# A change to a kernel

A Trainium2 kernel in raw Bass. Each change is traced through the code before it is run; then its result is given, and at the end why.

## The inputs

From the reference program:

~~~python
kernel_name = 'mk_seq_preln_d2_jaxref_r8_6b8b0d'
~~~

The reference program's inputs, by name, type and shape:

~~~text
L0_attn_x: float32 [4, 512, 128]
L0_attn_Wd_q_w: float32 [128, 64]
L0_attn_Wd_q_b: float32 [64]
L0_attn_Wu_q_w: float32 [64, 128]
L0_attn_Wu_q_b: float32 [128]
L0_attn_Wq_r_w: float32 [64, 128]
L0_attn_Wq_r_b: float32 [128]
L0_attn_Wk_r_w: float32 [128, 128]
L0_attn_Wk_r_b: float32 [128]
L0_attn_Wd_kv_w: float32 [128, 64]
L0_attn_Wd_kv_b: float32 [64]
L0_attn_Wu_k_w: float32 [64, 128]
L0_attn_Wu_k_b: float32 [128]
L0_attn_Wu_v_w: float32 [64, 128]
L0_attn_Wu_v_b: float32 [128]
L0_attn_Wo_w: float32 [128, 128]
L0_attn_Wo_b: float32 [128]
L0_ffn_Wqkv: float32 [6, 128, 3072]
L0_ffn_q_scale: float32 [6, 64]
L0_ffn_k_scale: float32 [6, 64]
L0_ffn_Wo: float32 [6, 1024, 128]
L0_ffn_ln_g: float32 [6, 128]
L0_ffn_ln_b: float32 [6, 128]
L0_ffn_W1: float32 [6, 128, 682]
L0_ffn_b1: float32 [6, 682]
L0_ffn_W2: float32 [6, 341, 128]
L0_ffn_b2: float32 [6, 128]
L1_attn_wq: float32 [128, 128]
L1_attn_bq: float32 [128]
L1_attn_wk: float32 [128, 128]
L1_attn_bk: float32 [128]
L1_attn_wv: float32 [128, 128]
L1_attn_bv: float32 [128]
L1_attn_wo: float32 [128, 128]
L1_attn_bo: float32 [128]
L1_ffn_gate_w: float32 [16, 128]
L1_ffn_w1: float32 [16, 128, 512]
L1_ffn_w2: float32 [16, 512, 128]
~~~

## The kernel

This version passes the check below. Parts that the changes do not touch are left out, as marked.

~~~python
from contextlib import ExitStack
import concourse.bass as bass
from concourse import mybir
import numpy as np
F32 = mybir.dt.float32
BF16 = mybir.dt.bfloat16
U32 = mybir.dt.uint32
I32 = mybir.dt.int32
ALU = mybir.AluOpType
ACT = mybir.ActivationFunctionType
AX = mybir.AxisListType
P = 128
BATCH, SEQ = 4, 512
TILES = SEQ // P
# ... lines 15 to 25 left out
DEPTH, LH, LD, WIN = 6, 16, 64, 32
PAIRS = LH // 2
INNER = LH * LD
# ... lines 29 to 36 left out
class Chain:
    def __init__(self, eng, sem, start):
        self.eng, self.sem, self.value = eng, sem, start
    def link(self, ins):
        ins.then_inc(self.sem, 1)
        self.value = self.value + 1
        self.eng.wait_ge(self.sem, self.value)
def build(nc, I, out):
    with ExitStack() as ctx:
        def sb(name, shape, dt=F32):
            return ctx.enter_context(nc.sbuf_tensor(name, shape, dt))
        def sem(name):
            return ctx.enter_context(nc.semaphore(name))
        bank = ctx.enter_context(nc.psum_tensor("bank", [P, 8, 512], F32))
        xT = sb("xT", [P, BATCH, SEQ])
        zT = sb("zT", [P, BATCH, SEQ])
# ... lines 53 to 60 left out
        rotC = sb("rotC", [P, TILES, 2 * LD])
        rotS = sb("rotS", [P, TILES, 2 * LD])
# ... lines 63 to 77 left out
        wqkv = sb("wqkv", [P, 3 * INNER])
        wol = sb("wol", [P, PAIRS, P])
        w1 = sb("w1", [P, 2 * FF])
        w2 = sb("w2", [P, 3, P])
        lb = sb("lb", [P, 10])
        qks = sb("qks", [P, 2, LD])
        rotCl = sb("rotCl", [P, TILES, 2 * LD])
        rotSl = sb("rotSl", [P, TILES, 2 * LD])
        xc = sb("xc", [P, SEQ])
        sqn = sb("sqn", [P, SEQ])
# ... lines 88 to 95 stand in the diff
        vD = vbuf[:, :].rearrange("p (w c r d) -> p w c r d", w=4, c=PAIRS, r=2)
        v2 = vbuf[:, :].rearrange("p (b w t) -> p b w t", b=2, w=4)
        big = sb("big", [P, 4, 2048])
        rotA, qn, sq, rotB = (big[:, j, :] for j in range(4))
        sc = sb("sc", [P, 4, 1024])
        mask_f = sc[:, 0, 0:768]
        oTl = sb("oTl", [P, PAIRS, SEQ])
# ... lines 103 to 108 stand in the diff
        qf, kf = gates[:, 2, :], hT[:, 2, :]
        parts = big[:, 0, :].bitcast(BF16).rearrange("p (a t) -> p a t", t=SEQ)
        nmp = big[:, 1, 0:512].rearrange("p (q c) -> p q c", c=P)
# ... lines 112 to 116 left out
        qst = oTl[:, :, :].bitcast(BF16).rearrange("p a (r t) -> p a r t", r=2)
        kst = vbuf[:, 0:2048].bitcast(BF16).rearrange("p (a t) -> p a t", t=SEQ)
# ... lines 119 to 138 left out
        ld_x, ld_c, ld_w = sem("ld_x"), sem("ld_c"), sem("ld_w")
        init, zeros_set, settled, masks_set = sem("init"), sem("zeros_set"), sem("settled"), sem("masks_set")
        x_tr, x_in = sem("x_tr"), sem("x_in")
        ln_mean, ln_c, ln_sq, ln_var, ln_r, ln_i, ln_out = (
            sem(n) for n in ("ln_mean", "ln_c", "ln_sq", "ln_var", "ln_r", "ln_i", "ln_out"))
        step_done = sem("step_done")
        a_lat, a_latc, a_q, a_k, a_v, a_vc = (sem(n) for n in ("a_lat", "a_latc", "a_q", "a_k", "a_v", "a_vc"))
        a_qf, a_kf, a_ch, a_ch1, a_rc = sem("a_qf"), sem("a_kf"), sem("a_ch"), sem("a_ch1"), sem("a_rc")
        a_sk, a_sq, a_ke, a_qe, a_qo, a_nm, a_tc, a_sm, a_me, a_mo = (
            sem(n) for n in ("a_sk", "a_sq", "a_ke", "a_qe", "a_qo", "a_nm", "a_tc", "a_sm", "a_me", "a_mo"))
        x_sum = sem("x_sum")
# ... lines 150 to 156 stand in the diff
        l_ra, l_yq, l_yk, l_tr, l_trc, l_s, l_e, l_p = (
            sem(n) for n in ("l_ra", "l_yq", "l_yk", "l_tr", "l_trc", "l_s", "l_e", "l_p"))
        l_pt, l_ptc, l_pv, l_on, l_ot, l_oc, l_wo, l_res, l_xf, l_fn = (
            sem(n) for n in ("l_pt", "l_ptc", "l_pv", "l_on", "l_ot", "l_oc", "l_wo", "l_res", "l_xf", "l_fn"))
        f_h, f_g, f_hd, f_y = sem("f_h"), sem("f_g"), sem("f_hd"), sem("f_y")
        m_lg, m_sh, m_ex, m_oh, m_cum, m_ch, m_idx = (
            sem(n) for n in ("m_lg", "m_sh", "m_ex", "m_oh", "m_cum", "m_ch", "m_idx"))
        m_tk, m_tkc, m_zero, m_sc, m_xd = (sem(n) for n in ("m_tk", "m_tkc", "m_zero", "m_sc", "m_xd"))
        m_w, m_yo = [[sem(f"{n}{j}") for j in range(2)] for n in ("m_w", "m_yo")]
        m_d, m_dc, m_h, m_hc, m_y, m_yc, m_g = (
            sem(n) for n in ("m_d", "m_dc", "m_h", "m_hc", "m_y", "m_yc", "m_g"))
        m_xo, m_fin, m_out = sem("m_xo"), sem("m_fin"), sem("m_out")
        block = ctx.enter_context(nc.Block())
        def settle(eng):
            eng.sem_inc(settled, 1)
        def ln_mean_of(pe, src, b0):
            pe.matmul(bank[:, b0, :], mean_w[:, :], src, start=True, stop=True).then_inc(ln_mean, 1)
        def ln_var_of(pe, k, b1):
            pe.wait_ge(ln_sq, k + 1)
            pe.matmul(bank[:, b1, :], mean_w[:, :], sqn[:, :], start=True, stop=True).then_inc(ln_var, 1)
        def ln_tensor(pe, k, src, b0, b1):
            ln_mean_of(pe, src, b0)
            ln_var_of(pe, k, b1)
        def ln_centre(dve, k, src, b0):
            dve.wait_ge(ln_mean, k + 1)
            dve.tensor_tensor(xc[:, :], src, bank[:, b0, :], ALU.subtract).then_inc(ln_c, 1)
        def ln_scale(dve, k, dst):
            dve.wait_ge(ln_r, k + 1)
            dve.reciprocal(sqn[:, :], rstd[:, :]).then_inc(ln_i, 1)
            dve.wait_ge(ln_i, k + 1)
            dve.tensor_tensor(dst, xc[:, :], sqn[:, :], ALU.mult).then_inc(ln_out, 1)
# ... lines 188 to 198 stand in the diff
            (packed_q[:, :, :], I["c_selq"]), (packed_k[:, :, :], I["c_selk"]), (packed_m[:, :], I["c_selm"]), (rotC[:, :, :], I["c_rotC"]), (rotS[:, :, :], I["c_rotS"]),
            (mask_f[:, 0:256], I["c_maskw"]), (mask_f[:, 256:768], I["c_maskr"]), (moe_c[:, :, :], I["c_moe"]),
            (upper[:, :], I["c_upper"]),
        ]
        def col(name):
            return I[name].rearrange("(p o) -> p o", o=1)
        gw = sb("gw", [P, NE])
        weight_loads = [
            (wdq[:, :], I["L0_attn_Wd_q_w"]), (wdkv[:, :], I["L0_attn_Wd_kv_w"]),
            (wuq[:, :], I["L0_attn_Wu_q_w"]), (wuk[:, :], I["L0_attn_Wu_k_w"]), (wuv[:, :], I["L0_attn_Wu_v_w"]),
            (wqr[:, 0, :], I["L0_attn_Wq_r_w"]), (wqr[:, 1, :], I["wqr_swapped"]),
# ... lines 210 to 220 left out
            (bias[:, 14:15], col("L1_attn_bv")), (bias[:, 15:16], col("L1_attn_bo")),
            (gw[:, :], I["gate_t"]),
        ]
# ... lines 224 to 230 stand in the diff
            sp.dma_start(big[:, 0, :].rearrange("p (a d) -> p a d", d=P), xrows).then_inc(ld_x, 16)
            for dst, src in const_loads + weight_loads:
                sp.dma_start(dst, src).then_inc(ld_c, 16)
            sp.wait_ge(zeros_set, 1)
            for j in range(5):
                sp.dma_start(disp[j * 512:(j + 1) * 512, :].rearrange("(p r) d -> p (r d)", r=4),
# ... lines 237 to 252 stand in the diff
                if not first:
                    sp.wait_ge(step_done, l * BATCH + LAYER0 + 1)
                sp.dma_start(w1[:, :], I["L0_ffn_W1"][l, :, :]).then_inc(ld_f, 16)
                sp.dma_start(w2[:, 0:2, :], I["L0_ffn_W2"][l, 0:256, :].rearrange("(a p) d -> p a d", p=P)).then_inc(ld_f, 16)
                sp.dma_start(w2[0:FCH[2][1], 2, :], I["L0_ffn_W2"][l, 256:FF, :]).then_inc(ld_f, 16)
                for j, name in enumerate(("L0_ffn_ln_g", "L0_ffn_ln_b", "L0_ffn_b2")):
                    sp.dma_start(lb[:, j:j + 1], I[name][l, :].rearrange("(p o) -> p o", o=1)).then_inc(ld_f, 16)
                for j in range(6):
                    c0, n = FCH[j % 3]
                    c0 += FF * (j // 3)
                    sp.dma_start(lb[0:n, 3 + j:4 + j], I["L0_ffn_b1"][l, c0:c0 + n].rearrange("(p o) -> p o", o=1)).then_inc(ld_f, 16)
# ... lines 264 to 266 left out
            sp.wait_ge(step_done, ATT1 + 1)
            for e in range(NE):
                if e >= 2:
                    sp.wait_ge(m_h, e - 1)
                    sp.wait_ge(m_y, e - 1)
                sp.dma_start(ew1[:, e % 2, :], I["L1_ffn_w1"][e]).then_inc(m_w[e % 2], 16)
                sp.dma_start(ew2[:, e % 2, :, :], I["L1_ffn_w2"][e].rearrange("(f p) d -> p f d", p=P)).then_inc(m_w[e % 2], 16)
            sp.wait_ge(m_fin, 4)
            sp.dma_start(out.rearrange("a (c p) d -> p (a c) d", p=P), fin).then_inc(m_out, 16)
            sp.wait_ge(m_out, 16)
# ... lines 277 to 284 stand in the diff
            def clear():
                pool.memset(nmp, 0.0).then_inc(a_clr, 1)
                pool.memset(va[:, :, :, AD + 1:], 0.0).then_inc(a_clr, 1)
                pool.memset(va[:, :, :, AD:AD + 1], 1.0).then_inc(a_clr, 1)
            clear()
            pool.wait_ge(step_done, LAYER0 + 1)
            pool.memset(vbuf[:, :], 0.0).then_inc(zeros_set, 1)
            pool.sem_inc(l_trs, 1)
            with pool.Fori(0, DEPTH) as l:
                pool.wait_ge(l_tab, l * 3 + 3)
                settle(pool)
                with pool.Fori(0, BATCH) as b:
                    for i in range(TILES):
                        T = (l * BATCH + b) * TILES + i
                        pool.wait_ge(l_qn, T + 1)
                        pool.wait_ge(l_trs, T + 1)
# ... lines 301 to 335 left out
        def _(pe):
# ... lines 337 to 451 left out
                    pe.matmul(bank[:, 5, :], wo[:, a, :], oT, start=True, stop=True).then_inc(a_wo, 1)
            attention(0)
            with pe.Fori(0, BATCH) as b:
# ... lines 455 to 506 stand in the diff
                    settle(pe)
                    for a in range(2):
                        pe.matmul(bank[:, 4 + a, :], maskw[:, min(i, 1), :], maskr[:, :], start=True, stop=False,
# ... lines 510 to 513 left out
                    settle(pe)
                    for c in range(PAIRS):
# ... lines 516 to 520 left out
                    m.then_inc(l_s, 1)
                def turn_p(i):
                    T = it * TILES + i
                    pe.wait_ge(l_p, T + 1)
# ... lines 525 to 527 left out
                def weigh(i):
                    T = it * TILES + i
                    pe.wait_ge(l_vc, 8 * T + 8)
                    pe.wait_ge(l_ptc, T + 1)
                    pe.wait_ge(l_e, T + 1)
                    settle(pe)
                    for c in range(PAIRS):
                        for w in range(4):
                            m = pe.matmul(bank[32 * w:32 * w + 32, 4 + c // 4, (c % 4) * P:(c % 4 + 1) * P],
                                          sc[:, 3, c * P + w * WIN:c * P + (w + 1) * WIN], vD[:, w, c, :, :],
                                          start=True, stop=True, tile_position=(0, 32 * w))
                    m.then_inc(l_pv, 1)
# ... lines 540 to 587 stand in the diff
                    c0, n = FCH[j]
                    pe.matmul(bank[0:n, 2 * j, :], w1[:, FF + c0:FF + c0 + n], xn[:, :], start=True, stop=True).then_inc(f_h, 1)
                    pe.matmul(bank[0:n, 2 * j + 1, :], w1[:, c0:c0 + n], xn[:, :], start=True, stop=True).then_inc(f_h, 1)
            def ffn_in_last(it):
                c0, n = FCH[2]
                pe.wait_ge(f_hd, 3 * it + 1)
                pe.matmul(bank[0:n, 0, :], w1[:, FF + c0:FF + c0 + n], xn[:, :], start=True, stop=True).then_inc(f_h, 1)
# ... lines 595 to 621 stand in the diff
                k = MOE0 + b
                pe.wait_ge(step_done, k + 1)
                ln_tensor(pe, k, xT[:, b, :], 0, 1)
            pe.wait_ge(step_done, MOE0 + BATCH + 1)
            zf = zT[:, :, :].rearrange("p b t -> p (b t)")
# ... lines 627 to 633 left out
            pe.wait_ge(zeros_set, 4)
# ... lines 635 to 672 left out
        def _(act):
# ... lines 674 to 714 left out
            for b in range(BATCH):
                act.wait_ge(x_tr, b + 1)
                act.activation(xT[:, b, :], bank[:, b, :], ACT.Copy).then_inc(x_in, 1)
            act.wait_ge(ld_c, LOADED)
            act.wait_ge(init, 5)
            attention(0)
# ... lines 721 to 774 stand in the diff
            def shift_half(it, b):
                act.wait_ge(l_res, it + 1)
                settle(act)
                act.activation(xf[0:64, :], zT[0:64, b, :], ACT.Copy).then_inc(l_xf, 1)
            def gate(it, j):
# ... lines 780 to 799 stand in the diff
                ln_scalar(act, MOE0 + b, 1)
            act.wait_ge(m_tk, 1)
            for q in range(4):
                act.activation(xtok[:, 4 * q:4 * q + 4, :], bank[:, 3 + q, :].rearrange("p (a d) -> p a d", d=P), ACT.Copy).then_inc(m_tkc, 1)
# ... lines 804 to 818 left out
        def _(dve):
            NEWTON = 2 + 3 * 3
            def inverse_root(ch, out, s):
                u = small[:, 5, :]
                ch.link(dve.tensor_scalar(s, s, 1e-24, None, ALU.max))
                ch.link(dve.tensor_scalar(out.bitcast(I32), s.bitcast(I32), -0.5, float(0x5F3759DF), ALU.mult, ALU.add))
                for _ in range(3):
                    ch.link(dve.scalar_tensor_tensor(out=u, in0=s, scalar=-0.5, in1=out, op0=ALU.mult, op1=ALU.mult))
                    ch.link(dve.tensor_tensor(u, u, out, ALU.mult))
                    ch.link(dve.scalar_tensor_tensor(out=out, in0=u, scalar=1.5, in1=out, op0=ALU.add, op1=ALU.mult))
            def attention(a):
                base = ATT1 if a else 0
                with dve.Fori(0, BATCH) as b:
# ... lines 832 to 896 left out
                    dve.scalar_tensor_tensor(out=xT[:, b, :], in0=bank[:, 5, :], scalar=bias[:, 9 + 6 * a:10 + 6 * a],
                                             in1=xT[:, b, :], op0=ALU.add, op1=ALU.add).then_inc(step_done, 1)
# ... lines 899 to 902 left out
            dve.wait_ge(init, 5)
            dve.wait_ge(masks_set, 2)
            dve.memset(tick[:, :], 0.0).then_inc(step_done, 1)
            attention(0)
            with dve.Fori(0, BATCH) as b:
                k = SEED + b
                dve.wait_ge(step_done, k + 1)
                ln_vector(dve, k, xT[:, b, :], zT[:, b, :], 0, 1)
                dve.wait_ge(ln_out, k + 1)
# ... lines 912 to 1001 stand in the diff
                dve.tensor_scalar(xn[:, :], sqn[:, :], lb[:, 0:1], lb[:, 1:2], ALU.mult, ALU.add).then_inc(l_fn, 1)
            def hidden(it, j):
                n = FCH[j][1]
                dve.wait_ge(f_h, 6 * it + 2 * j + 2)
                dve.wait_ge(f_g, 3 * it + j + 1)
                dve.scalar_tensor_tensor(out=hT[0:n, j, :], in0=bank[0:n, 2 * (j % 2) + 1, :], scalar=lb[0:n, 3 + j:4 + j],
# ... lines 1008 to 1041 stand in the diff
            dve.wait_ge(x_sum, BATCH)
            attention(1)
            with dve.Fori(0, BATCH) as b:
                k = MOE0 + b
                dve.wait_ge(step_done, k + 1)
                ln_vector(dve, k, xT[:, b, :], zT[:, b, :], 0, 1)
                dve.wait_ge(ln_out, k + 1)
                dve.memset(tick[:, :], 0.0).then_inc(step_done, 1)
# ... lines 1050 to 1095 left out
            for q in range(4):
                dve.wait_ge(m_xo, q + 1)
                dve.wait_ge(m_g, 16 * NT)
                for i in range(4 * q, 4 * q + 4):
                    last = dve.scalar_tensor_tensor(out=fin[:, i, :], in0=gat[:, i, :], scalar=wgt[:, i:i + 1],
# ... lines 1101 to 1189 left out
~~~

## The check

Each version is built for the chip and then run in the instruction-level simulator with its race detector on. The run must end, and the outputs must be finite and agree with the reference within bounds. A version can fail by a data race, a semaphore race, a deadlock, NaN or inf, wrong values, a read of memory that it has not written, or a refusal by the build. The simulator fills memory that was never written with NaN and refuses most reads of bytes that still belong to an earlier tile.

## Change 1, to the kernel above

~~~diff
--- before.py
+++ after.py
@@ -88,8 +88,7 @@
         xn = xc
         tick = sb("tick", [P, 1])
         eps = sb("eps", [P, 1])
-        xs = sb("xs", [P, WIN + SEQ])
-        xf = sb("xf", [P, SEQ])
+        xs = sb("xs", [P, 2, WIN + SEQ])
         kD = sb("kD", [P, 2, PAIRS, 2, WIN + P])
         qT = sb("qT", [P, 2, PAIRS, P])
         vbuf = sb("vbuf", [P, 4096])
@@ -103,6 +102,7 @@
         small = sb("small", [P, 8, 32])
         gates = sb("gates", [P, 3, SEQ])
         rstd = gates[:, 2, :]
+        xf = gates[:, 0, :]
         hT = sb("hT", [P, 3, SEQ])
         cq, ckv = hT[0:64, 0, :], hT[0:64, 1, :]
         tA, tB = gates[:, 0, :], gates[:, 1, :]
@@ -150,7 +150,7 @@
         a_clr, a_s, a_mx, a_t, a_st, a_p, a_pv, a_oc, a_ob = (
             sem(n) for n in ("a_clr", "a_s", "a_mx", "a_t", "a_st", "a_p", "a_pv", "a_oc", "a_ob"))
         a_on, a_ot, a_otc, a_wo = sem("a_on"), sem("a_ot"), sem("a_otc"), sem("a_wo")
-        ld_qkv, ld_f = sem("ld_qkv"), sem("ld_f")
+        ld_s, ld_qk, ld_v, ld_f = sem("ld_s"), sem("ld_qk"), sem("ld_v"), sem("ld_f")
         l_chr, l_chs, l_tab, l_kh, l_trs = sem("l_chr"), sem("l_chs"), sem("l_tab"), sem("l_kh"), sem("l_trs")
         l_xs, l_qk, l_v, l_sq, l_vc, l_qn, l_rb = (
             sem(n) for n in ("l_xs", "l_qk", "l_v", "l_sq", "l_vc", "l_qn", "l_rb"))
@@ -188,11 +188,15 @@
         def ln_vector(dve, k, src, dst, b0, b1):
             ln_centre(dve, k, src, b0)
             ln_scale(dve, k, dst)
-        def ln_scalar(act, k, b1):
+        def ln_squares(act, k):
             act.wait_ge(ln_c, k + 1)
             act.activation(sqn[:, :], xc[:, :], ACT.Square).then_inc(ln_sq, 1)
+        def ln_root(act, k, b1):
             act.wait_ge(ln_var, k + 1)
             act.activation(rstd[:, :], bank[:, b1, :], ACT.Sqrt, bias=eps[:, 0:1]).then_inc(ln_r, 1)
+        def ln_scalar(act, k, b1):
+            ln_squares(act, k)
+            ln_root(act, k, b1)
         const_loads = [
             (mean_w[:, :], I["c_mean"]), (ropeC[:, :, :], I["c_ropeC"]), (ropeS[:, :, :], I["c_ropeS"]),
             (onesrow[:, :], I["c_onesrow"]),
@@ -224,7 +228,7 @@
         xrows = I["L0_attn_x"].rearrange("a (c p) d -> p (a c) d", p=P)
         LOADED = 16 * (len(const_loads) + len(weight_loads))
         SEED, LAYER0, ATT1, MOE0 = BATCH, 2 * BATCH, (2 + DEPTH) * BATCH, (3 + DEPTH) * BATCH
-        LDQ, LDF = 3 * 16, 13 * 16
+        LDF = 13 * 16
         @block.sync
         def _(sp):
             sp.dma_start(ident[:, :], I["c_ident"]).then_inc(ld_x, 16)
@@ -237,16 +241,18 @@
                              oTl[:, 0, :]).then_inc(m_zero, 16)
             def load_layer(l, first):
                 if not first:
-                    sp.wait_ge(l_v, l * (4 * TILES * BATCH))
-                    settle(sp)
-                    sp.wait_ge(l_qk, l * (TILES * BATCH))
-                    settle(sp)
-                sp.dma_start(wqkv[:, :], I["L0_ffn_Wqkv"][l, :, :]).then_inc(ld_qkv, 16)
-                if not first:
                     sp.wait_ge(l_tab, l * 3)
                     settle(sp)
                 for j, name in enumerate(("L0_ffn_q_scale", "L0_ffn_k_scale")):
-                    sp.dma_start(qks[:, j, :], I[name][l, :].rearrange("(o d) -> o d", o=1).broadcast_to([P, LD])).then_inc(ld_qkv, 16)
+                    sp.dma_start(qks[:, j, :], I[name][l, :].rearrange("(o d) -> o d", o=1).broadcast_to([P, LD])).then_inc(ld_s, 16)
+                if not first:
+                    sp.wait_ge(l_qk, l * (TILES * BATCH))
+                    settle(sp)
+                sp.dma_start(wqkv[:, 0:2 * INNER], I["L0_ffn_Wqkv"][l, :, 0:2 * INNER]).then_inc(ld_qk, 16)
+                if not first:
+                    sp.wait_ge(l_v, l * (4 * TILES * BATCH))
+                    settle(sp)
+                sp.dma_start(wqkv[:, 2 * INNER:], I["L0_ffn_Wqkv"][l, :, 2 * INNER:]).then_inc(ld_v, 16)
                 if not first:
                     sp.wait_ge(l_wo, l * BATCH)
                 sp.dma_start(wol[:, :, :], I["L0_ffn_Wo"][l, :, :].rearrange("(a p) d -> p a d", p=P)).then_inc(ld_f, 16)
@@ -277,8 +283,8 @@
         @block.gpsimd
         def _(pool):
             pool.memset(oTl[:, :, :], 0.0).then_inc(zeros_set, 1)
-            pool.memset(xs[:, 0:WIN + 1], 0.0).then_inc(init, 1)
-            pool.memset(xf[:, 0:1], 0.0).then_inc(init, 1)
+            pool.memset(xs[:, 0, 0:WIN + 1], 0.0).then_inc(init, 1)
+            pool.memset(xs[:, 1, 0:WIN + 1], 0.0).then_inc(init, 1)
             pool.memset(kD[:, 0, :, :, :], 0.0).then_inc(init, 1)
             pool.memset(kD[:, 1, :, :, :], 0.0).then_inc(init, 1)
             pool.memset(eps[:, :], EPS).then_inc(init, 1)
@@ -455,52 +461,65 @@
                 k = SEED + b
                 pe.wait_ge(step_done, k + 1)
                 ln_tensor(pe, k, xT[:, b, :], 0, 1)
-            def tiles(l, b, tail):
+            def project_qk(it, b, i, tail):
+                T = it * TILES + i
+                x = xs[:, (b + i // TILES) % 2, :]
+                if i == TILES:
+                    pe.wait_ge(l_xs, 2 * it + 4)
+                    if b == BATCH - 1:
+                        pe.wait_ge(ld_qk, it * 4 + 20)
+                if not (b == 0 and i == 0):
+                    pe.wait_ge(l_qn, T)
+                if tail and i == 2:
+                    pe.wait_ge(l_res, it)
+                if tail and i == 3:
+                    pe.wait_ge(ln_r, LAYER0 + it)
+                if tail and i >= 4:
+                    pe.wait_ge(f_hd, 3 * it + i - 5)
+                s = WIN + (i % TILES) * P
+                for c in range(4):
+                    m = pe.matmul(bank[:, c, :], x[:, s:s + P],
+                                  wqkv[:, c * 512:(c + 1) * 512], start=True, stop=True)
+                m.then_inc(l_qk, 1)
+            def project_v(it, b, i, tail):
+                T = it * TILES + i
+                x = xs[:, (b + i // TILES) % 2, :]
+                wv = wqkv[:, 2 * INNER:].rearrange("p (a r d) -> p r a d", r=2, d=LD)
+                if i == TILES and b == BATCH - 1:
+                    pe.wait_ge(ld_v, it * 4 + 20)
+                if i >= 1:
+                    pe.wait_ge(l_ptc, T)
+                for w in range(4):
+                    if tail and w == 1 and i == 1:
+                        pe.wait_ge(ln_c, LAYER0 + it)
+                    if tail and w == 1 and i == TILES:
+                        pe.wait_ge(step_done, LAYER0 + it + 1)
+                    if w >= 2:
+                        pe.wait_ge(l_vc, 8 * T + 2 * (w - 1))
+                    s = (i % TILES) * P + w * WIN
+                    for r in range(2):
+                        m = pe.matmul(bank[64 * r:64 * r + 64, 6 + w % 2, :], x[:, s:s + 2 * WIN],
+                                      wv[:, r, :, :], start=True, stop=True)
+                    m.then_inc(l_v, 1)
+            def tiles(l, b, tail, follow):
                 it = l * BATCH + b
-                def project_qk(i):
+                def turn_qk(i):
                     T = it * TILES + i
                     if i >= 1 or tail:
-                        pe.wait_ge(l_qn, T)
-                    if tail and i == 3:
-                        pe.wait_ge(f_hd, 3 * it - 1)
-                    for c in range(4):
-                        m = pe.matmul(bank[:, c, :], xs[:, WIN + i * P:WIN + (i + 1) * P],
-                                      wqkv[:, c * 512:(c + 1) * 512], start=True, stop=True)
-                    m.then_inc(l_qk, 1)
-                def project_v(i):
-                    T = it * TILES + i
-                    wv = wqkv[:, 2 * INNER:].rearrange("p (a r d) -> p r a d", r=2, d=LD)
-                    if i >= 1:
-                        pe.wait_ge(l_ptc, T)
-                    for w in range(4):
-                        if w >= 2:
-                            pe.wait_ge(l_vc, 8 * T + 2 * (w - 1))
-                        s = i * P + w * WIN
-                        for r in range(2):
-                            m = pe.matmul(bank[64 * r:64 * r + 64, 6 + w % 2, :], xs[:, s:s + 2 * WIN],
-                                          wv[:, r, :, :], start=True, stop=True)
-                        m.then_inc(l_v, 1)
-                def turn_qk(i):
-                    T = it * TILES + i
-                    if i >= 1:
                         pe.wait_ge(l_on, T)
-                    elif tail:
-                        pe.wait_ge(ln_r, LAYER0 + it)
-                        pe.wait_ge(ln_c, LAYER0 + it)
                     pe.wait_ge(l_yq, T + 1)
                     for c in range(PAIRS):
                         t = pe.transpose(bank[:, 4 + c // 4, (c % 4) * P:(c % 4 + 1) * P], rotB[:, c * P:(c + 1) * P], ident[:, :])
                     t.then_inc(l_tr, 1)
-                    if i >= 1:
+                    if i >= 1 or tail:
                         pe.wait_ge(l_oc, T)
                     else:
-                        pe.wait_ge(l_vc, 8 * T + 8)
+                        pe.wait_ge(l_vc, 8)
                     pe.wait_ge(l_yk, T + 1)
                     for c in range(PAIRS):
                         t = pe.transpose(bank[:, 6 + c // 4, (c % 4) * P:(c % 4 + 1) * P],
                                          rotB[:, INNER + c * P:INNER + (c + 1) * P], ident[:, :])
-                    t.then_inc(l_tr, 1)
-                    pe.sem_inc(l_trs, 1)
+                    t.then_inc(l_trs, 1)
                 def scores(i):
                     T = it * TILES + i
                     pe.wait_ge(l_trc, 3 * T + 1)
@@ -540,48 +559,42 @@
                 def turn_o(i):
                     T = it * TILES + i
                     pe.wait_ge(l_on, T + 1)
-                    if i + 1 < TILES:
+                    if i + 1 < TILES or follow:
                         pe.wait_ge(l_vc, 8 * T + 16)
                     else:
                         pe.wait_ge(l_ptc, T + 1)
                     for c in range(PAIRS):
                         t = pe.transpose(bank[:, 6 + c // 4, (c % 4) * P:(c % 4 + 1) * P], sc[:, 2, c * P:(c + 1) * P], ident[:, :])
                     t.then_inc(l_ot, 1)
-                pe.wait_ge(l_xs, 2 * it + 2)
-                if tail:
-                    pe.wait_ge(step_done, LAYER0 + it)
-                project_qk(0)
-                if tail:
-                    project_out(it - 1)
-                project_v(0)
-                if tail:
-                    ffn_mean(it - 1)
-                project_qk(1)
-                if tail:
-                    ffn_var(it - 1)
+                if tail and b == 1:
+                    pe.wait_ge(ld_f, (it - 1) * (LDF // BATCH) + LDF)
                 for i in range(TILES):
                     turn_qk(i)
-                    if tail and i >= 1:
-                        pe.wait_ge(l_qn, it * TILES + min(i + 2, TILES))
-                        (ffn_in, ffn_in_last, ffn_out)[i - 1](it - 1)
+                    if tail:
+                        pe.wait_ge(l_qn, it * TILES + (i + 2 if i + 1 < TILES or follow else TILES))
+                        (project_out, ffn_var, ffn_in, ffn_in_last)[i](it - 1)
                     scores(i)
-                    if i + 2 < TILES:
-                        project_qk(i + 2)
+                    if i + 2 < TILES or follow:
+                        project_qk(it, b, i + 2, tail)
                     turn_p(i)
                     weigh(i)
-                    if i + 1 < TILES:
-                        project_v(i + 1)
+                    if tail and i == 0:
+                        ffn_mean(it - 1)
+                    if tail and i == TILES - 1:
+                        ffn_out(it - 1)
+                    if i + 1 < TILES or follow:
+                        project_v(it, b, i + 1, tail)
                     turn_o(i)
             def project_out(it):
                 pe.wait_ge(l_oc, (it + 1) * TILES)
                 for c in range(PAIRS):
-                    m = pe.matmul(bank[:, 4, :], wol[:, c, :], oTl[:, c, :], start=(c == 0), stop=(c == PAIRS - 1))
+                    m = pe.matmul(bank[:, 0, :], wol[:, c, :], oTl[:, c, :], start=(c == 0), stop=(c == PAIRS - 1))
                 m.then_inc(l_wo, 1)
             def ffn_mean(it):
-                pe.wait_ge(l_xf, 2 * it + 2)
-                ln_mean_of(pe, xf[:, :], 5)
+                pe.wait_ge(l_xf, 3 * it + 3)
+                ln_mean_of(pe, xf, 7)
             def ffn_var(it):
-                ln_var_of(pe, LAYER0 + it, 4)
+                ln_var_of(pe, LAYER0 + it, 0)
             def ffn_in(it):
                 pe.wait_ge(l_fn, it + 1)
                 for j in range(2):
@@ -595,27 +608,33 @@
                 pe.matmul(bank[0:n, 1, :], w1[:, c0:c0 + n], xn[:, :], start=True, stop=True).then_inc(f_h, 1)
             def ffn_out(it):
                 for j in range(3):
-                    pe.wait_ge(f_hd, 3 * it + max(j, 1) + 1)
+                    pe.wait_ge(f_hd, 3 * it + j + 1)
                     n = FCH[j][1]
-                    m = pe.matmul(bank[:, 2, :], w2[0:n, j, :], hT[0:n, j, :], start=(j == 0), stop=(j == 2))
+                    m = pe.matmul(bank[:, 7, :], w2[0:n, j, :], hT[0:n, j, :], start=(j == 0), stop=(j == 2))
                 m.then_inc(f_y, 1)
-            with pe.Fori(0, DEPTH) as l:
-                pe.wait_ge(ld_qkv, l * LDQ + LDQ)
-                pe.wait_ge(zeros_set, 2)
-                pe.wait_ge(step_done, l * BATCH + LAYER0 + 1)
-                settle(pe)
-                tiles(l, 0, False)
-                pe.wait_ge(ld_f, l * LDF + LDF)
-                settle(pe)
-                with pe.Fori(1, BATCH) as b:
-                    tiles(l, b, True)
-                last = l * BATCH + BATCH - 1
-                project_out(last)
-                ffn_mean(last)
-                ffn_var(last)
-                ffn_in(last)
-                ffn_in_last(last)
-                ffn_out(last)
+            pe.wait_ge(ld_qk, 16)
+            pe.wait_ge(ld_v, 16)
+            pe.wait_ge(zeros_set, 2)
+            pe.wait_ge(step_done, LAYER0 + 1)
+            pe.wait_ge(l_xs, 2)
+            project_qk(0, 0, 0, False)
+            project_v(0, 0, 0, False)
+            project_qk(0, 0, 1, False)
+            tiles(0, 0, False, True)
+            with pe.Fori(0, DEPTH - 1) as l:
+                for b in range(1, BATCH):
+                    tiles(l, b, True, True)
+                tiles(l + 1, 0, True, True)
+            for b in range(1, BATCH):
+                tiles(DEPTH - 1, b, True, b + 1 < BATCH)
+            last = DEPTH * BATCH - 1
+            project_out(last)
+            ffn_mean(last)
+            ffn_var(last)
+            pe.wait_ge(ln_r, LAYER0 + last + 1)
+            ffn_in(last)
+            ffn_in_last(last)
+            ffn_out(last)
             pe.wait_ge(x_sum, BATCH)
             attention(1)
             with pe.Fori(0, BATCH) as b:
@@ -721,54 +740,57 @@
             with act.Fori(0, BATCH) as b:
                 act.wait_ge(step_done, SEED + b + 1)
                 ln_scalar(act, SEED + b, 1)
-            def tiles(l, b, tail):
+            def shifted(it, b):
+                act.activation(xs[0:64, b % 2, WIN:], zT[0:64, b, :], ACT.Copy).then_inc(l_xs, 1)
+            def squares(T):
+                act.wait_ge(l_qk, T + 1)
+                act.activation(sq, bank[:, 0:4, :].rearrange("p a t -> p (a t)"), ACT.Square).then_inc(l_sq, 1)
+            def values(T):
+                for w in range(4):
+                    act.wait_ge(l_v, 4 * T + w + 1)
+                    for r in range(2):
+                        act.activation(vD[64 * r:64 * r + 64, w, :, r, :],
+                                       bank[64 * r:64 * r + 64, 6 + w % 2, :].rearrange("p (c d) -> p c d", d=LD),
+                                       ACT.Copy).then_inc(l_vc, 1)
+            def tiles(l, b, tail, follow):
                 it = l * BATCH + b
-                if tail:
-                    act.wait_ge(l_v, 4 * TILES * it)
-                    settle(act)
-                act.activation(xs[0:64, WIN:], zT[0:64, b, :], ACT.Copy).then_inc(l_xs, 1)
-                def squares(i):
-                    T = it * TILES + i
-                    act.wait_ge(l_qk, T + 1)
-                    act.activation(sq, bank[:, 0:4, :].rearrange("p a t -> p (a t)"), ACT.Square).then_inc(l_sq, 1)
-                def values(i):
-                    T = it * TILES + i
-                    for w in range(4):
-                        act.wait_ge(l_v, 4 * T + w + 1)
-                        for r in range(2):
-                            act.activation(vD[64 * r:64 * r + 64, w, :, r, :],
-                                           bank[64 * r:64 * r + 64, 6 + w % 2, :].rearrange("p (c d) -> p c d", d=LD),
-                                           ACT.Copy).then_inc(l_vc, 1)
-                squares(0)
-                values(0)
-                if tail:
-                    shift_half(it - 1, b - 1)
-                    ln_scalar(act, LAYER0 + it - 1, 4)
-                squares(1)
                 for i in range(TILES):
                     T = it * TILES + i
-                    act.wait_ge(l_tr, 2 * T + 1)
+                    act.wait_ge(l_tr, T + 1)
                     act.activation(qT[:, i % 2, :, :], bank[:, 4:6, :].rearrange("p a (c t) -> p (a c) t", t=P), ACT.Copy).then_inc(l_trc, 1)
-                    act.wait_ge(l_tr, 2 * T + 2)
+                    act.wait_ge(l_trs, T + 2)
                     settle(act)
                     for r in range(2):
                         act.activation(kD[64 * r:64 * r + 64, i % 2, :, r, WIN:],
                                        bank[64 * r:64 * r + 64, 6:8, :].rearrange("p a (c t) -> p (a c) t", t=P), ACT.Copy).then_inc(l_trc, 1)
+                    if tail and i == 0:
+                        shift_half(it - 1, (b - 1) % BATCH)
                     if tail and i == 1:
+                        ln_root(act, LAYER0 + it - 1, 0)
+                    if tail and i == 2:
                         gate(it - 1, 0)
                         gate(it - 1, 1)
-                    if tail and i == 2:
+                    if tail and i == 3:
                         gate(it - 1, 2)
                     act.wait_ge(l_e, T + 1)
                     act.activation(sc[:, 1, :], sc[:, 0, :], ACT.Exp, scale=8.0).then_inc(l_p, 1)
                     act.wait_ge(l_pt, T + 1)
                     act.activation(sc[:, 3, :], bank[:, 6:8, :].rearrange("p a t -> p (a t)"), ACT.Copy).then_inc(l_ptc, 1)
-                    if i + 2 < TILES:
-                        squares(i + 2)
-                    if i + 1 < TILES:
+                    if i == 1 and follow:
+                        if tail:
+                            act.wait_ge(l_v, 4 * TILES * it)
+                            settle(act)
+                        act.wait_ge(step_done, LAYER0 + it + (0 if tail else 1))
+                        settle(act)
+                        shifted(it, (b + 1) % BATCH)
+                    if i + 2 < TILES or follow:
+                        squares(T + 2)
+                    if i + 1 < TILES or follow:
                         act.wait_ge(l_pv, T + 1)
                         settle(act)
-                        values(i + 1)
+                        values(T + 1)
+                    if tail and i == 0:
+                        ln_squares(act, LAYER0 + it - 1)
                     act.wait_ge(l_ot, T + 1)
                     act.activation(oTl[:, :, i * P:(i + 1) * P],
                                    bank[:, 6:8, :].rearrange("p a (c t) -> p (a c) t", t=P), ACT.Copy).then_inc(l_oc, 1)
@@ -780,20 +802,25 @@
                 n = FCH[j][1]
                 act.wait_ge(f_h, 6 * it + 2 * j + 1)
                 act.activation(gates[0:n, j, :], bank[0:n, 2 * (j % 2), :], ACT.Gelu, bias=lb[0:n, 6 + j:7 + j]).then_inc(f_g, 1)
-            with act.Fori(0, DEPTH) as l:
-                act.wait_ge(zeros_set, 2)
-                act.wait_ge(step_done, l * BATCH + LAYER0 + 1)
-                settle(act)
-                tiles(l, 0, False)
-                act.wait_ge(ld_f, l * LDF + LDF)
-                settle(act)
-                with act.Fori(1, BATCH) as b:
-                    tiles(l, b, True)
-                last = l * BATCH + BATCH - 1
-                shift_half(last, BATCH - 1)
-                ln_scalar(act, LAYER0 + last, 4)
-                for j in range(3):
-                    gate(last, j)
+            act.wait_ge(zeros_set, 2)
+            act.wait_ge(step_done, LAYER0 + 1)
+            shifted(0, 0)
+            squares(0)
+            values(0)
+            squares(1)
+            tiles(0, 0, False, True)
+            act.wait_ge(ld_f, LDF)
+            with act.Fori(0, DEPTH - 1) as l:
+                for b in range(1, BATCH):
+                    tiles(l, b, True, True)
+                tiles(l + 1, 0, True, True)
+            for b in range(1, BATCH):
+                tiles(DEPTH - 1, b, True, b + 1 < BATCH)
+            last = DEPTH * BATCH - 1
+            shift_half(last, BATCH - 1)
+            ln_scalar(act, LAYER0 + last, 0)
+            for j in range(3):
+                gate(last, j)
             attention(1)
             with act.Fori(0, BATCH) as b:
                 act.wait_ge(step_done, MOE0 + b + 1)
@@ -912,90 +939,101 @@
                 dve.memset(tick[:, :], 0.0).then_inc(step_done, 1)
             ss, nrm = small[:, 0, :], small[:, 1, :]
             mx, den, rden = small[:, 2, 0:LH], small[:, 3, 0:LH], small[:, 4, 0:LH]
-            def tiles(l, b, tail):
+            def norm(T):
+                ch = Chain(dve, l_chr, T * (NEWTON + 1))
+                dve.wait_ge(l_sq, T + 1)
+                ch.link(dve.tensor_reduce(ss, sq.rearrange("p (h d) -> p h d", d=LD), AX.X, ALU.add))
+                inverse_root(ch, nrm, ss)
+                dve.tensor_tensor(qn.rearrange("p (h d) -> p h d", d=LD),
+                                  bank[:, 0:4, :].rearrange("p a (h d) -> p (a h) d", d=LD),
+                                  nrm.unsqueeze(2).broadcast_to([P, 2 * LH, LD]), ALU.mult).then_inc(l_qn, 1)
+            def rotate_1(T, i):
+                dve.wait_ge(l_qn, T + 1)
+                if not (isinstance(T, int) and T == 0):
+                    dve.wait_ge(l_yk, T)
+                dve.tensor_tensor(rotA.rearrange("p (a h d) -> p a h d", a=2, h=LH), qn.rearrange("p (a h d) -> p a h d", a=2, h=LH),
+                                  rotCl[:, i, :].rearrange("p (a d) -> p a d", a=2).unsqueeze(2).broadcast_to([P, 2, LH, LD]),
+                                  ALU.mult).then_inc(l_ra, 1)
+            def rotate_2(T):
+                dve.wait_ge(l_ra, T + 1)
+                dve.wait_ge(l_rb, 2 * T + 2)
+                dve.tensor_tensor(rotB[:, 0:INNER], rotA[:, 0:INNER], rotB[:, 0:INNER], ALU.add).then_inc(l_yq, 1)
+            def softmax(T):
+                ch = Chain(dve, l_chs, T * 3)
+                dve.wait_ge(l_s, T + 1)
+                s3 = bank[:, 4:6, :].rearrange("p a (h j) -> p (a h) j", j=64)
+                ch.link(dve.tensor_reduce(mx, s3, AX.X, ALU.max))
+                dve.tensor_tensor(sc[:, 0, :].rearrange("p (h j) -> p h j", j=64), s3,
+                                  mx.unsqueeze(2).broadcast_to([P, LH, 64]), ALU.subtract).then_inc(l_e, 1)
+            def sums(T):
+                ch = Chain(dve, l_chs, T * 3 + 1)
+                dve.wait_ge(l_p, T + 1)
+                ch.link(dve.tensor_reduce(den, sc[:, 1, :].rearrange("p (h j) -> p h j", j=64), AX.X, ALU.add))
+                ch.link(dve.reciprocal(rden, den))
+            def normalise(T):
+                dve.wait_ge(l_pv, T + 1)
+                dve.tensor_tensor(sc[:, 2, :].rearrange("p (h d) -> p h d", d=LD),
+                                  bank[:, 4:6, :].rearrange("p a (h d) -> p (a h) d", d=LD),
+                                  rden.unsqueeze(2).broadcast_to([P, LH, LD]), ALU.mult).then_inc(l_on, 1)
+            def rotate(T, i):
+                norm(T)
+                rotate_1(T, i)
+            def shifted(b):
+                dve.tensor_copy(xs[64:P, b % 2, WIN + 1:], zT[64:P, b, 0:SEQ - 1]).then_inc(l_xs, 1)
+            def tables(k):
+                dve.wait_ge(ld_s, k)
+                h = LD // 2
+                qk2 = qks[:, :, :]
+                dve.tensor_tensor(rotCl[:, :, :].rearrange("p c (a d) -> p c a d", a=2), rotC[:, :, :].rearrange("p c (a d) -> p c a d", a=2),
+                                  qk2.unsqueeze(1).broadcast_to([P, TILES, 2, LD]), ALU.mult).then_inc(l_tab, 1)
+                for lo in range(2):
+                    o, s = (slice(0, h), slice(h, LD)) if lo == 0 else (slice(h, LD), slice(0, h))
+                    last = dve.tensor_tensor(rotSl[:, :, :].rearrange("p c (a d) -> p c a d", a=2)[:, :, :, o],
+                                             rotS[:, :, :].rearrange("p c (a d) -> p c a d", a=2)[:, :, :, o],
+                                             qk2[:, :, s].unsqueeze(1).broadcast_to([P, TILES, 2, h]), ALU.mult)
+                    last.then_inc(l_tab, 1)
+            def tiles(l, b, tail, follow):
                 it = l * BATCH + b
-                if tail:
-                    dve.wait_ge(l_v, 4 * TILES * it)
-                    settle(dve)
-                dve.tensor_copy(xs[64:P, WIN + 1:], zT[64:P, b, 0:SEQ - 1]).then_inc(l_xs, 1)
-                def norm(i):
+                for i in range(TILES):
                     T = it * TILES + i
-                    ch = Chain(dve, l_chr, T * (NEWTON + 1))
-                    dve.wait_ge(l_sq, T + 1)
-                    ch.link(dve.tensor_reduce(ss, sq.rearrange("p (h d) -> p h d", d=LD), AX.X, ALU.add))
-                    inverse_root(ch, nrm, ss)
-                    dve.tensor_tensor(qn.rearrange("p (h d) -> p h d", d=LD),
-                                      bank[:, 0:4, :].rearrange("p a (h d) -> p (a h) d", d=LD),
-                                      nrm.unsqueeze(2).broadcast_to([P, 2 * LH, LD]), ALU.mult).then_inc(l_qn, 1)
-                def rotate_1(i):
-                    T = it * TILES + i
-                    dve.wait_ge(l_qn, T + 1)
-                    if i >= 1 or tail:
-                        dve.wait_ge(l_yk, T)
-                    dve.tensor_tensor(rotA.rearrange("p (a h d) -> p a h d", a=2, h=LH), qn.rearrange("p (a h d) -> p a h d", a=2, h=LH),
-                                      rotCl[:, i, :].rearrange("p (a d) -> p a d", a=2).unsqueeze(2).broadcast_to([P, 2, LH, LD]),
-                                      ALU.mult).then_inc(l_ra, 1)
-                def rotate_2(i):
-                    T = it * TILES + i
-                    dve.wait_ge(l_ra, T + 1)
-                    dve.wait_ge(l_rb, 2 * T + 2)
-                    dve.tensor_tensor(rotB[:, 0:INNER], rotA[:, 0:INNER], rotB[:, 0:INNER], ALU.add).then_inc(l_yq, 1)
-                def softmax(i):
-                    T = it * TILES + i
-                    ch = Chain(dve, l_chs, T * 3)
-                    dve.wait_ge(l_s, T + 1)
-                    s3 = bank[:, 4:6, :].rearrange("p a (h j) -> p (a h) j", j=64)
-                    ch.link(dve.tensor_reduce(mx, s3, AX.X, ALU.max))
-                    dve.tensor_tensor(sc[:, 0, :].rearrange("p (h j) -> p h j", j=64), s3,
-                                      mx.unsqueeze(2).broadcast_to([P, LH, 64]), ALU.subtract).then_inc(l_e, 1)
-                def sums(i):
-                    T = it * TILES + i
-                    ch = Chain(dve, l_chs, T * 3 + 1)
-                    dve.wait_ge(l_p, T + 1)
-                    ch.link(dve.tensor_reduce(den, sc[:, 1, :].rearrange("p (h j) -> p h j", j=64), AX.X, ALU.add))
-                    ch.link(dve.reciprocal(rden, den))
-                def normalise(i):
-                    T = it * TILES + i
-                    dve.wait_ge(l_pv, T + 1)
-                    dve.tensor_tensor(sc[:, 2, :].rearrange("p (h d) -> p h d", d=LD),
-                                      bank[:, 4:6, :].rearrange("p a (h d) -> p (a h) d", d=LD),
-                                      rden.unsqueeze(2).broadcast_to([P, LH, LD]), ALU.mult).then_inc(l_on, 1)
-                def rotate(i):
-                    norm(i)
-                    if i == 0 and tail:
-                        residual(it - 1, b - 1)
-                    rotate_1(i)
-                rotate(0)
-                if tail:
-                    centre(it - 1)
-                rotate_2(0)
-                rotate(1)
-                for i in range(TILES):
-                    if tail and i == 1:
+                    if tail and i == 0:
+                        residual(it - 1, (b - 1) % BATCH)
+                    if tail and i == 2:
                         hidden(it - 1, 0)
                         hidden(it - 1, 1)
-                    if tail and i == 2:
+                    if tail and i == 3:
                         hidden(it - 1, 2)
-                    softmax(i)
+                    softmax(T)
+                    if tail and i == 1:
+                        scale_norm(it - 1)
+                    sums(T)
+                    if i + 1 < TILES or follow:
+                        rotate_2(T + 1)
+                    normalise(T)
                     if tail and i == 0:
-                        scale_norm(it - 1)
+                        centre(it - 1)
                     if tail and i == 3:
-                        ffn_end(it - 1, b - 1)
-                    sums(i)
-                    if i + 1 < TILES:
-                        rotate_2(i + 1)
-                    normalise(i)
-                    if i + 2 < TILES:
-                        rotate(i + 2)
+                        ffn_end(it - 1, (b - 1) % BATCH)
+                    if follow and i == 1:
+                        if tail:
+                            dve.wait_ge(l_v, 4 * TILES * it)
+                            settle(dve)
+                        shifted((b + 1) % BATCH)
+                    if follow and i == 2 and b == BATCH - 1:
+                        tables(l * 32 + 64)
+                        dve.wait_ge(l_tab, l * 3 + 6)
+                    if i + 2 < TILES or follow:
+                        rotate(T + 2, (i + 2) % TILES)
             def residual(it, b):
                 dve.wait_ge(l_wo, it + 1)
-                dve.tensor_tensor(zT[:, b, :], bank[:, 4, :], zT[:, b, :], ALU.add).then_inc(l_res, 1)
+                dve.tensor_tensor(zT[:, b, :], bank[:, 0, :], zT[:, b, :], ALU.add).then_inc(l_res, 1)
                 dve.wait_ge(l_res, it + 1)
                 settle(dve)
+                dve.memset(xf[64:P, 0:1], 0.0).then_inc(l_xf, 1)
                 dve.tensor_copy(xf[64:P, 1:], zT[64:P, b, 0:SEQ - 1]).then_inc(l_xf, 1)
             def centre(it):
-                dve.wait_ge(l_xf, 2 * it + 2)
-                ln_centre(dve, LAYER0 + it, xf[:, :], 5)
+                dve.wait_ge(l_xf, 3 * it + 3)
+                ln_centre(dve, LAYER0 + it, xf, 7)
             def scale_norm(it):
                 ln_scale(dve, LAYER0 + it, sqn[:, :])
                 dve.wait_ge(ln_out, LAYER0 + it + 1)
@@ -1008,34 +1046,30 @@
                                          in1=gates[0:n, j, :], op0=ALU.add, op1=ALU.mult).then_inc(f_hd, 1)
             def ffn_end(it, b):
                 dve.wait_ge(f_y, it + 1)
-                dve.scalar_tensor_tensor(out=zT[:, b, :], in0=bank[:, 2, :], scalar=lb[:, 2:3],
+                dve.scalar_tensor_tensor(out=zT[:, b, :], in0=bank[:, 7, :], scalar=lb[:, 2:3],
                                          in1=zT[:, b, :], op0=ALU.add, op1=ALU.add).then_inc(step_done, 1)
-            with dve.Fori(0, DEPTH) as l:
-                dve.wait_ge(ld_qkv, l * LDQ + LDQ)
-                dve.wait_ge(step_done, l * BATCH + LAYER0 + 1)
-                h = LD // 2
-                qk2 = qks[:, :, :]
-                dve.tensor_tensor(rotCl[:, :, :].rearrange("p c (a d) -> p c a d", a=2), rotC[:, :, :].rearrange("p c (a d) -> p c a d", a=2),
-                                  qk2.unsqueeze(1).broadcast_to([P, TILES, 2, LD]), ALU.mult).then_inc(l_tab, 1)
-                for lo in range(2):
-                    o, s = (slice(0, h), slice(h, LD)) if lo == 0 else (slice(h, LD), slice(0, h))
-                    dve.tensor_tensor(rotSl[:, :, :].rearrange("p c (a d) -> p c a d", a=2)[:, :, :, o],
-                                      rotS[:, :, :].rearrange("p c (a d) -> p c a d", a=2)[:, :, :, o],
-                                      qk2[:, :, s].unsqueeze(1).broadcast_to([P, TILES, 2, h]), ALU.mult).then_inc(l_tab, 1)
-                dve.wait_ge(l_tab, l * 3 + 3)
-                settle(dve)
-                tiles(l, 0, False)
-                dve.wait_ge(ld_f, l * LDF + LDF)
-                settle(dve)
-                with dve.Fori(1, BATCH) as b:
-                    tiles(l, b, True)
-                last = l * BATCH + BATCH - 1
-                residual(last, BATCH - 1)
-                centre(last)
-                scale_norm(last)
-                for j in range(3):
-                    hidden(last, j)
-                ffn_end(last, BATCH - 1)
+            dve.wait_ge(step_done, LAYER0 + 1)
+            tables(32)
+            dve.wait_ge(l_tab, 3)
+            shifted(0)
+            rotate(0, 0)
+            rotate_2(0)
+            rotate(1, 1)
+            tiles(0, 0, False, True)
+            dve.wait_ge(ld_f, LDF)
+            with dve.Fori(0, DEPTH - 1) as l:
+                for b in range(1, BATCH):
+                    tiles(l, b, True, True)
+                tiles(l + 1, 0, True, True)
+            for b in range(1, BATCH):
+                tiles(DEPTH - 1, b, True, b + 1 < BATCH)
+            last = DEPTH * BATCH - 1
+            residual(last, BATCH - 1)
+            centre(last)
+            scale_norm(last)
+            for j in range(3):
+                hidden(last, j)
+            ffn_end(last, BATCH - 1)
             with dve.Fori(0, BATCH) as b:
                 dve.wait_ge(step_done, ATT1 + 1)
                 dve.tensor_tensor(xT[:, b, :], xT[:, b, :], zT[:, b, :], ALU.add).then_inc(x_sum, 1)
~~~

### Trace

1. The hunks in order.
 - Buffers: `xs` becomes `[P, 2, WIN + SEQ]`. `xf` loses its tensor and becomes `gates[:, 0, :]`.
 - Semaphores: `ld_qkv` splits into `ld_s`, `ld_qk`, `ld_v`.
 - `ln_scalar` splits into `ln_squares` and `ln_root`. `LDQ` goes.
 - Sync queue: scales, QK weights and V weights load separately.
 - Pool: zeroes both `xs` halves instead of `xf` column 0.
 - PE: `project_qk`/`project_v` run ahead across batch and layer (`follow`). `project_out` and `ffn_var` use bank 0, `ffn_mean` and `ffn_out` bank 7. The K transpose increments `l_trs`.
 - ACT and DVE: the same pipelining. `tables` runs in batch 3, `l_xf` rises by 3 per item, `ffn_end` reads bank 7.

2. Space and start values. `xs` grows by 544*4 = 2176 bytes and `xf` gives back 2048, so growth is 128 bytes per partition. `init` still gets five increments. For `xf`, rows 0 to 63 come from `shift_half`, rows 64 up from `memset(xf[64:P, 0:1])` plus the copy into `1:`. That is three increments, and `ffn_mean` waits `3 * it + 3`, so every byte is written before its read.

3. Load counts. `tables(32)` matches two scale loads of 16. In the loop, `tables(l * 32 + 64)` gives 64 at l=0 and 192 at l=4, the full count for layer l+1. `ld_qk` at batch 3: it=3 gives 32, it=19 gives 96, which is 16(l+2). `ld_v` has the same arithmetic. `ld_f` at b=1: it=1 gives 208, it=5 gives 416, it=21 gives 1248 = 6*208. ACT and DVE take `lb` only behind PE results (`ln_var`, `f_h`) issued after that wait.

4. Are weights overwritten while read? The QK load waits `l_qk` at 16l and the V load `l_v` at 64l, the counts after every tile of the earlier layers. `wol` waits `l_wo` at 4l, reached by `project_out(4l-1)` inside `tiles(l, 0)`. `w1` and `lb` wait `step_done` at 4l+9, which is `ffn_end(4l-1)`. All close.

5. `rotCl`/`rotSl` rewritten at b=3, i=2: `rotate_2(T + 1)` in that same iteration has waited `l_ra` T+2 and `l_rb` 2(T+1)+2, so tile 3's multiplies are over. The DVE wait `l_tab` at 3l+6 follows the writes.

6. `xs` halves. At b, i=1, the other half is rewritten after `l_v` reaches 16*it, when item it-1 has finished its V products. PE reads item it+1 after `l_xs` at 2*it+4. For b=3 the source `zT[:, 0, :]` was finished by `ffn_end(4l)`, below the waited `step_done` of LAYER0+it. Closed.

7. Banks 0 to 3. At i=0, `project_out` waits `l_qn` T+2, so tile 1 has been normed. `project_qk` with i=2 waits `l_res` it. At i=1, `ffn_var` waits `l_qn` for tile 2, and `project_qk` with i=3 waits `ln_r` LAYER0+it. At i=2, `ffn_in` is followed by a wait of `f_hd` 3it-1, and at i=3 `ffn_in_last` by 3it. Each reader of those banks is covered.

8. Bank 7, first use. At i=0, `ffn_mean` comes after `weigh`, which waited `l_ptc` T+1, so ACT has left bank 7. `project_v` i=1 at w=1 waits `ln_c` LAYER0+it, which is `centre`'s read. Good.

9. Bank 7, second use. At i=3 `ffn_out(it - 1)` writes bank 7, and DVE reads it in `ffn_end`. With `follow`, `project_v` index 4 at w=1 waits `step_done` LAYER0+it+1, exactly what `ffn_end(it-1)` reaches. `turn_o` then waits `l_vc` 8T+16, behind that. What happens when `follow` is False?

10. `follow` is False only for `tiles(DEPTH - 1, 3, True, False)`: it=23, and at i=3, T=95. PE issues, in order: `weigh(3)` with `l_pv` 96, `ffn_out(22)` with `f_y` 23 into `bank[:, 7, :]`, no `project_v`, then `turn_o(3)`. The last waits `l_on` 96 and, on the else branch, `l_ptc` 96. It then transposes into `bank[:, 6 + c // 4, ...]`, where c=4..7 writes all of bank 7.

11. DVE at that iteration: `softmax(95)`, `sums(95)`, `normalise(95)` with `l_on` 96, and only then `ffn_end(22, 2)`. This waits `f_y` 23 and reads `bank[:, 7, :]` into `zT[:, 2, :]`. Does `l_on` 96 imply the read? No: its increment comes from the instruction before the read. Does `l_ptc` 96 imply it? ACT raised that before `weigh`. No PE wait on `step_done` 31 (8+23) lies between `ffn_out(22)` and `turn_o(3)`, since the only such line is in the skipped `project_v`.

12. So PE writes of bank 7 and the DVE read of bank 7 both come right behind `normalise(95)` and `ffn_out(22)`, and nothing orders one after the other. The Trainium skill's PSUM page states that a TensorE write and a VectorE read on one bank and quadrant at once raise a collision, and that the chip does not arbitrate. Here both span all partitions. The values are at stake too, because a transpose landing first replaces the FFN output of batch 2.

13. Could something stop the run earlier? On deadlock, DVE `residual` at i=0 needs `l_wo`, which PE issues before `scores`. ACT `shift_half` needs `l_res` before Exp. `ln_root` at i=1 needs `ln_var`, issued before `scores(1)`. `hidden` at i=2 needs `f_h` and `f_g`, neither waiting on softmax of that tile. `ffn_end` needs `f_y`, issued after `weigh(3)`, which `normalise` also needs. No cycle appears.

14. `l_trs` mixes one Pool increment with PE's. ACT's T+2 needs both, and PE's first increment waits on `l_yk`, which follows Pool's own start. K halves in banks 6 and 7 wait `l_oc` T. `sq` is guarded by `l_qn` before the next `l_qk`. The K-carry code of Pool is left out, so its lines are not judged.

15. Weighing: loads, `xs`, tables, bank 0 and the steady-state use of bank 7 close. The unclosed spot is the final tile of the final layer, where `turn_o` overwrites bank 7 with nothing ordering it after `ffn_end(22)`. The missing order holds on every schedule, and the race detector is on. The forecast is a data race on PSUM bank 7.

Verdict before the run: it fails with a data race (chance of passing: 5 in 100).

### Result

The version failed with a data race.

~~~text
PsumBankConflict: PSUM bank conflict (core 0): DVE READ(bank) and the earlier PE WRITE(bank) both use PSUM bank 7, partitions 0-31, and nothing orders them: the earlier instruction is PE instruction #12297 and engine DVE is only synchronized with PE instructions through #12289.
Prior Instruction I-5955 :  PE Matmult out=[dt.float32@bank_set+3968:[[4096, 128], [1, 128]]] in=[dt.float32@ident_set:[[128, 128], [1, 128]], dt.float32@sc_set+2944:[[4096, 128], [1, 128]]] start_tensor_calc=True stop_tensor_calc=True is_transpose=True tile_size=(128, 128) tile_position=(0, 0)  update:S[l_ot]++1
Current Instruction I-11401 : DVE TensorScalarPtr wait:S[f_y]>=23 out=[dt.float32@zT_set+1024:[[2048, 128], [1, 512]]] in=[dt.float32@bank_set+3584:[[4096, 128], [1, 512]], dt.float32@lb_set+2:[[10, 128], [1, 1]], dt.float32@zT_set+1024:[[2048, 128], [1, 512]]] op0=AluOpType.add reverse0=False op1=AluOpType.add reverse1=False apply_transpose=False is_tensor_scalar_addr=False is_scalar_tensor_tensor=True is_tensor_tensor_scan=False negate_second_output=False  update:S[step_done]++1
~~~

## Trying a fix

Steps 9 to 11 of the trace found this fault: PE instruction #12297, the eighth transpose of turn_o(3), reaches bank 7 before the DVE read waiting for f_y 23. DVE knows PE only through #12289, the end of ffn_out(22). ffn_end(22) brings step_done to 32; PE needs that count.

~~~diff
--- before.py
+++ after.py
@@ -564,4 +564,5 @@
                     else:
                         pe.wait_ge(l_ptc, T + 1)
+                        pe.wait_ge(step_done, LAYER0 + it + 1)
                     for c in range(PAIRS):
                         t = pe.transpose(bank[:, 6 + c // 4, (c % 4) * P:(c % 4 + 1) * P], sc[:, 2, c * P:(c + 1) * P], ident[:, :])
~~~

The else branch is taken only at it=23, i=3. PE now waits for step_done 32, which ffn_end(22) supplies after its bank 7 read. That read needs only f_y 23 and l_on 96's work, both independent of turn_o(3), so no cycle appears. No buffer or increment is added. The closing sequence and the left-out attention and Pool code could still hide a second fault, but the printed tail closes by its waits. Chance of passing: 85 in 100.

The patched version passed the check.

The pass confirms the added wait and that no deadlock follows; the patched version was not run on a chip. The patch cures the fault. It gives up only the overlap of `ffn_end(22)` with the eight transposes and what follows them in that one tile; the prefetch and the bank moves stay. By the code, placing `ffn_end` before `normalise` would also order the pair through `l_on`, which no run tested.

## Why change 1 failed

The rule comes from the message and the PSUM skill page: a TensorE write and a VectorE read of one bank and quadrant must be ordered.

Before the change `ffn_out` wrote `bank[:, 2, :]`, disjoint from the transposes in banks 6 and 7. DVE also ran `ffn_end` before `normalise`, so the wait for `l_on` in `turn_o` covered its read. The change moved both the bank and the read.

A chip could raise the collision, or read transposed data instead of the FFN output; not run.

The trace in hindsight. Steps 10 to 12 decided it: they named the iteration, both instructions and the missing wait. The message confirms the pair and that nothing orders it; the patched version's pass confirms the wait. Step 11 is false in one number: "No PE wait on `step_done` 31 (8+23)". The skipped line asks for LAYER0 + it + 1 = 8 + 23 + 1 = 32; 31 is already reached by `ffn_end(21)`, so a wait on 31 would not protect the read. Step 9 had the formula right. Step 14 says that Pool's carry code is left out and not judged. The pass bears out, in the simulator, the orderings that steps 4 to 9 rely on and the absence of a cycle in step 13.

To carry over. When a PSUM result moves to a bank that a later stage reuses, and the guarding wait sits in a conditional prefetch, run the final iteration where the prefetch is skipped and check that some wait still covers the reader.
